# Transformer decoder layer with two attention stages and routed experts

A Trainium2 kernel in raw Bass, and a series of changes to it. Each change is traced through the code, then its result is given.

The kernel runs one decoder layer over 8 blocks of 128 tokens: 16 attention steps (8 of a first attention, 8 of a second one over `ctxs`), then grouped top-8 routing and 33 expert units per half. Each engine has its own hand-written program: `sp` issues DMAs, `pe` does matmuls and transposes into eight PSUM banks, `act` and `dve` copy those banks out and do the pointwise work, and `pool` handles side jobs in SBUF. Query and key stacks reach `qst` and `kst` partly through PSUM copies and partly through rows sent to DRAM and back. All ordering between engines comes from counted semaphores such as `q_stacked`, `qst_ready`, `rows_got` and `v_copied`, each awaited at an explicit number. Within one engine, the order is program order plus explicit waits.

## The inputs

The reference program's inputs, by name, type and shape:

~~~text
x: float32 [8, 128, 128]
ctx_1024: float32 [8, 128, 128]
mask_Bx1xSxS2_bk1: bool [8, 1, 128, 128]
L0_attn_Wq_w: float32 [128, 128]
L0_attn_Wq_b: float32 [128]
L0_attn_Wk_w: float32 [128, 128]
L0_attn_Wk_b: float32 [128]
L0_attn_Wv_w: float32 [128, 128]
L0_attn_Wv_b: float32 [128]
L0_attn_convq_w: float32 [128, 128, 3]
L0_attn_convq_b: float32 [128]
L0_attn_convk_w: float32 [128, 128, 3]
L0_attn_convk_b: float32 [128]
L0_attn_qproj_w: float32 [128, 256]
L0_attn_qproj_b: float32 [128]
L0_attn_kproj_w: float32 [128, 256]
L0_attn_kproj_b: float32 [128]
L0_attn_tau1_w: float32 [256, 1, 3]
L0_attn_tau1_b: float32 [256]
L0_attn_tau2_w: float32 [16, 256, 1]
L0_attn_tau2_b: float32 [16]
L0_attn_del1_w: float32 [256, 1, 3]
L0_attn_del1_b: float32 [256]
L0_attn_del2_w: float32 [16, 256, 1]
L0_attn_del2_b: float32 [16]
L0_attn_out_w: float32 [128, 128]
L0_attn_out_b: float32 [128]
L0_xattn_Wq: float32 [128, 128]
L0_xattn_bq: float32 [128]
L0_xattn_Wk: float32 [128, 128]
L0_xattn_bk: float32 [128]
L0_xattn_Wv: float32 [128, 128]
L0_xattn_bv: float32 [128]
L0_xattn_Wo: float32 [128, 128]
L0_xattn_bo: float32 [128]
L0_ffn_router_w: float32 [64, 128]
L0_ffn_e_bias: float32 [64]
L0_ffn_Wg: float32 [64, 128, 64]
L0_ffn_Wu: float32 [64, 128, 64]
L0_ffn_Wd: float32 [64, 64, 128]
L0_ffn_SWg: float32 [128, 128]
L0_ffn_SWu: float32 [128, 128]
L0_ffn_SWd: float32 [128, 128]
~~~

## The kernel

This version passes the check below. Parts that the changes do not touch are left out, as marked.

~~~python
from contextlib import ExitStack
import concourse.bass as bass
from concourse import mybir
F32 = mybir.dt.float32
F32R = mybir.dt.float32r
F16 = mybir.dt.float16
BF16 = mybir.dt.bfloat16
I32 = mybir.dt.int32
U8 = mybir.dt.uint8
ALU = mybir.AluOpType
ACT = mybir.ActivationFunctionType
AX = mybir.AxisListType
P = 128
B = 8
T = B * P
H, DK = 16, 8
G = 4
J = H // G
HALF = T // 2
E, I = 64, 64
PAIRS = E * I // P
GE = 8
TOP_GROUPS, TOP_K = 4, 8
ROUTE_SCALE = 2.5
EPS = 1e-5
STEPS = 2 * B
S_MAX = 2 * G
Q_PARTS, K_PARTS = (0, 1, 0), (0, 0, 1)
PER_HALF = PAIRS + 1
UNITS = 2 * PER_HALF
LAG = 3
RING = 8
ROWS = 4
FIRST = RING - ROWS
BODY = 8
LOOPS = ((8, 2), (40, 3))
SCALE = DK ** -0.5
MASKED = -1e15 / SCALE
TAKEN = -3e38
RSQRT_MAGIC = 1597463007.0
PACK_A = dict(ident=P, woT=P, ones_rows=1, wqT=P, wkT=P, wvT=P, cq=3 * P, ck=3 * P, qp1T=P, qp2T=P, kp1T=P, kp2T=P,
              tau1=6, tau1b=2, del1=6, del1b=2, tau2T=32, del2T=32,
              bq=1, bk=1, cqb=1, ckb=1, qpb=1, kpb=1, tau2b=1, bv=P, bo=P, del2b=H)
PACK_B = dict(wq=P, wk=P, wv=P, wo=P, bq=1, bk=1, bv=P, bo=P, routerT=E, e_bias=E)
def columns(pack):
    at, out = 0, {}
    for name, n in pack.items():
        out[name] = (at, at + n)
        at += n
    return out, at
def decoder_layer(nc, x, ctxT, mask, pack_a, pack_b, w3, rowsd, outT):
    cols_a, n_a = columns(PACK_A)
    cols_b, n_b = columns(PACK_B)
    with ExitStack() as ctx:
        def sb(name, shape, dt=F32):
            return ctx.enter_context(nc.sbuf_tensor(name, shape, dt))
        def sem(name):
            return ctx.enter_context(nc.semaphore(name))
        bank = [ctx.enter_context(nc.psum_tensor(f"bank{i}", [P, 512], F32)) for i in range(8)]
        split_rows = nc.dram_tensor("split_rows", (3, P, 3, T), F32, kind="Internal").ap()
        kept = cols_a["ones_rows"][1]
        SPREAD = 2 * FIRST - 2
        pa = sb("pa", [P, max(n_a, kept + SPREAD * I)])
        pb = sb("pb", [P, n_b])
        A = lambda name: pa[:, cols_a[name][0]:cols_a[name][1]]
# ... lines 66 to 110 left out
        HB, HE = B // 2, B // 2 * E
# ... lines 112 to 216 left out
        def chain(eng, step):
            count = [0]
            def link(ins):
                ins.then_inc(step, 1)
                count[0] += 1
                eng.wait_ge(step, count[0])
            return link, count
        def normalise(eng, link, n, lo, hi, fused):
            v, y, a, vh = (nwt[:, i, lo:hi] for i in range(4))
            eng.wait_ge(stats_ready, B * n + hi)
            link(eng.tensor_scalar(v, mv[:, lo:hi, 1], EPS, None, ALU.add))
            link(eng.tensor_scalar(vh, v, -0.5, None, ALU.mult))
# ... lines 229 to 237 left out
            if n > 0:
                eng.wait_ge(xT_done, 2 * n - 1 + lo // 4)
            for b in range(lo, hi):
                eng.tensor_scalar(xn[:, b, :], xres[:, b, :], mv[:, b, 0:1], nwt[:, 1, b:b + 1],
                                  ALU.subtract, ALU.mult).then_inc(xn_ready, 1)
        def add_bias(eng, bias, lo, hi, done):
            eng.wait_ge(xn_ready, done)
            eng.tensor_tensor(xres[:, lo:hi, :], xres[:, lo:hi, :],
                              bias.unsqueeze(1).broadcast_to([P, hi - lo, P]), ALU.add).then_inc(bias_added, 1)
        def wait(eng, signal, value):
            if not isinstance(value, int) or value > 0:
                eng.wait_ge(signal, value)
        def loaded(it, k):
            return 16 * it + (16 * (k // RING) + 16)
        def spread_in(it, k):
            before = k // ROWS - 1 - (1 if k > PER_HALF and k % ROWS == PER_HALF % ROWS else 0)
            return 32 * (BODY // ROWS) * it + (32 * before + 32)
        def over_units(eng, body, last, first=0):
            n = first
            for start, trips in LOOPS:
                if n <= start:
                    for k in range(n, start):
                        body(0, k)
                    with eng.Fori(0, trips) as it:
                        for k in range(start, start + BODY):
                            body(it, k)
                    n = start + BODY * trips
            for k in range(n, last):
                body(0, k)
        @block.sync
        def _(sp):
            sp.dma_start(xres[:, :, :], x.rearrange("(b p) d -> p b d", p=P)).then_inc(ld_x, 16)
            sp.dma_start(pa[:, 0:n_a], pack_a).then_inc(ld_a, 16)
            sp.dma_start(ctxs[:, :, :], ctxT.rearrange("p (b t) -> p b t", b=B)).then_inc(ld_ctx, 16)
            sp.dma_start(pb[:, :], pack_b).then_inc(ld_b, 16)
            sp.dma_start(masku[:, :, :], mask.rearrange("b q k -> q b k")).then_inc(ld_mask, 16)
            w3v = w3.rearrange("p (n m c) -> p n m c", m=3, c=P)
            for pair in range(RING):
                sp.dma_start(ring[:, pair, :, :], w3v[:, pair, :, :]).then_inc(ld_w[pair], 16)
            def put_rows(i, hl, first, parts):
                for m, a in enumerate(parts):
                    sp.dma_start(split_rows[i, :, m, P * first:T],
                                 hl[:, a, first:B, :].bitcast(F32).rearrange("p b t -> p (b t)")).then_inc(rows_put[i], 16)
            def get_rows(i, st, lo, hi, quarters):
                src = split_rows[i].rearrange("(g j d) m t -> j (d m) g t", g=G, j=J)
                for j in quarters:
                    sp.dma_start(st[32 * j + S_MAX:32 * j + 32, :, lo:hi, :].bitcast(F32).rearrange("p g b t -> p g (b t)"),
                                 src[j, :, :, P * lo:P * hi]).then_inc(rows_got[i + (1 if i == 2 and lo else 0)], 16)
            def move_rows(s):
                if s == 1:
                    sp.wait_ge(khi_ready, 2)
                    sp.wait_ge(klo_ready, 2)
                    put_rows(0, khl[0], 4, K_PARTS)
                if s == 2:
                    sp.wait_ge(qhi_ready, 2)
                    sp.wait_ge(qlo_ready, 2)
                    put_rows(1, qhl, 4, Q_PARTS)
                    sp.wait_ge(rows_put[0], 48)
                    sp.wait_ge(kst_filled, 1)
                    get_rows(0, kst[0], 4, B, range(J))
                if s == 3:
                    sp.wait_ge(rows_put[1], 48)
                    sp.wait_ge(qst_cleared, 1)
                    get_rows(1, qst, 4, B, range(J))
                if s == 4:
                    sp.wait_ge(khi_ready, 4)
                    sp.wait_ge(klo_ready, 4)
                    put_rows(2, khl[1], 0, K_PARTS)
                if s == 5:
                    sp.wait_ge(rows_put[2], 48)
                    sp.wait_ge(kst_filled, 2)
                    get_rows(2, kst[1], 0, 4, range(J))
                if s == 6:
                    get_rows(2, kst[1], 4, B, range(2))
                if s == 7:
                    get_rows(2, kst[1], 4, B, range(2, J))
            sp.wait_ge(rows_ready, 3)
            for s in range(1, STEPS):
                n, b = s // B, s % B
                if s < 4:
                    sp.wait_ge(kst_ready, G)
                elif s < B:
                    sp.wait_ge(rows_got[0], 64)
                else:
                    sp.wait_ge(rows_got[2 + b // 4], 64)
                wait(sp, scored, G * (s - 1))
                for j in range(J):
# ... lines 325 to 327 left out
            def load(it, k):
                n, pair = BODY * it + k, BODY * it + k % PER_HALF
                if not isinstance(it, int) or n < UNITS:
                    sp.wait_ge(wlogu_ready, n + (1 - RING))
                    sp.wait_ge(wlod_ready, n + (1 - RING))
                    src = w3v[:, pair, :, :] if isinstance(it, int) else w3v[:, bass.ds(pair, 1), :, :]\
                        .rearrange("p o m c -> p (o m) c")
                    sp.dma_start(ring[:, k % RING, :, :], src).then_inc(ld_w[k % RING], 16)
                kc = k - ROWS
                c = kc // PER_HALF
                if kc == PER_HALF + 1:
                    rows_out(1)
                if kc != PER_HALF:
                    sp.wait_ge(gate_scaled, BODY * it + (kc + 1 - ROWS))
                    e0 = 2 * BODY * it + (2 * (kc - PER_HALF * c) - 2)
                    for r in range(2):
                        src = rowsd[c, bass.ds(e0 + r, 1), :] if not isinstance(it, int) else rowsd[c, e0 + r:e0 + r + 1, :]
                        sp.dma_start(spread[I * r:I * r + I, kc % ROWS, :, :].rearrange("p b t -> p (b t)"),
                                     src.broadcast_to([I, HALF])).then_inc(ld_c[kc % ROWS], 16)
            def rows_out(c):
                sp.wait_ge(rowsT_copied, c + 1)
                sp.dma_start(rowsd[c, :, :], coef_rows[:, c, :]).then_inc(rows_stored, 16)
                sp.wait_ge(rows_stored, 16 * (c + 1))
# ... lines 351 to 357 left out
        def _(pe):
            def half(t, c, shift=1):
                return t[:, 4 * c:4 * c + 4, shift:shift + P]
            def mm(out, lhsT, rhs, start=True, stop=True):
                return pe.matmul(out, lhsT, rhs, start=start, stop=stop)
            def turn_inputs(n, c, out):
                for b in range(4 * c, 4 * c + 4):
                    pe.wait_ge(xn_ready, B * n + b + 1)
                    last = pe.transpose(out[:, P * (b % 4):P * (b % 4) + P], xn[:, b, :], ident)
                last.then_inc(xT_done, 1)
            def stack(out, m, hl, c, g, signal):
                mm(out[:, :], pick[:, m, g, :], hl[:, 0, 4 * c:4 * c + 4, :], True, False)
                mm(out[:, :], pick[:, m + 1, g, :], hl[:, 1, 4 * c:4 * c + 4, :], False, True).then_inc(signal, 1)
            pe.wait_ge(ld_a, 16)
            for n, (conv_w, proj, bias) in enumerate((("cq", "qp2T", "cqb"), ("ck", "kp2T", "ckb"))):
                for k in range(3):
# ... lines 374 to 403 left out
            for c in range(2):
                mm(bank[1 + c][:, :], Bw("wk"), ctxs[:, 4 * c:4 * c + 4, :]).then_inc(k2_done, 1)
            def values(n, c, out):
                for b in range(4 * c, 4 * c + 4):
                    last = mm(out[:, P * (b % 4):P * (b % 4) + P], xnT[:, b, 1:1 + P] if n == 0 else ctxs[:, b, :],
                              A("wvT") if n == 0 else Bw("wv"))
                last.then_inc(v_done, 1)
# ... lines 411 to 423 left out
            for b in range(B):
                for r in range(2):
                    last = mm(bank[3][:, H * b:H * b + H], conv[:, 2 + r, b, :], pa[:, d0 + H * r:d0 + H * r + H],
                              r == 0, r == 1)
            last.then_inc(delta_done, 1)
            def second_values(c):
                wait(pe, v_copied, 2 * c + 1)
                values(1, c, bank[7])
            def scores(s, g):
# ... lines 433 to 437 left out
                elif g == 0:
                    pe.wait_ge(kbd_ready[s % 2], 16 * J * ((s + 1) // 2))
                    if s == 4:
                        pe.wait_ge(rows_got[1], 64)
                if n == 1 and b % 4 == 0:
                    pe.wait_ge(qst_odd if g % 2 else qst_ready, (0 if g % 2 else G) + 2 * (b // 4) + g // 2 + 1)
                wait(pe, maxed, i - 1)
                out = bank[i % 2]
# ... lines 446 to 480 left out
            def turn_out(s):
                pe.wait_ge(o_copied, s + 1)
                wait(pe, residual, s)
                for g in range(G):
                    last = pe.transpose(bank[6][:, P * g:P * g + P], oT[:, g, :], ident)
                last.then_inc(o_turned, 1)
            def turn_on(s):
                pe.wait_ge(normed, s + 1)
                pe.transpose(bank[6][:, 0:P], on[:, :, :].rearrange("p h d -> p (h d)"), ident)\
                    .then_inc(on_turned, 1)
            def project(s):
                pe.wait_ge(on_copied, s + 1)
                mm(bank[6][:, P:2 * P], onT[:, :], A("woT") if s < B else Bw("wo")).then_inc(projected, 1)
            def second_inputs(c):
                pe.wait_ge(v_copied, 4)
                pe.wait_ge(qst_ready, G + 2 * c)
                turn_inputs(1, c, bank[7])
            def second_queries(c):
                pe.wait_ge(xT_copied, 3 + c)
                mm(bank[7][:, :], Bw("wq"), half(xnT, c)).then_inc(q_done, 1)
            def second_stack(c, g):
                pe.wait_ge(qlo_ready, 3 + c)
                if g == 2:
                    pe.wait_ge(qst_ready, G + 2 * c + 1)
                if g == 3:
                    pe.wait_ge(qst_odd, 2 * c + 1)
                stack(bank[7 - 2 * (g % 2)], 0, qhl, c, g, q_stacked)
            r0, r1 = cols_b["routerT"]
            def router_scores(c, out):
                pe.wait_ge(x3T_ready, c + 1)
                for b in range(4 * c, 4 * c + 4):
                    last = mm(out[:, E * (b % 4):E * (b % 4) + E], xnT[:, b, 1:1 + P], pb[:, r0:r1])
                last.then_inc(logits_done, 1)
# ... lines 514 to 523 left out
            for s in range(STEPS + 1):
# ... lines 525 to 542 left out
                if s == 0:
                    pe.wait_ge(klo_ready, 4)
                    pe.wait_ge(khi_ready, 4)
                    pe.wait_ge(delta_sum, 1)
                if s == 1:
                    pe.wait_ge(v_copied, 1)
                    pe.wait_ge(bank4_zeroed, 1)
                    pe.wait_ge(values_scaled, 1)
                if s == B - 2:
# ... lines 552 to 594 left out
            def accumulate_residual(b):
                pe.wait_ge(residual, B + b + 1)
                pe.matmul(bank[b // 4][:, P * (b % 4):P * (b % 4) + P], xres[:, b, :], ident,
                          start=(b % 4 == 0), stop=False, skip_group_check=True)
# ... lines 599 to 609 left out
            def turn_coefficients(c):
                pe.wait_ge(coef_ready, c + 1)
                for b in range(4):
                    last = pe.transpose(bank[6 - 5 * c][0:E, P * b:P * b + P], coef[:, b, :], ident)
                last.then_inc(rowsT_done, 1)
            pe.wait_ge(xhi_ready, 1)
            pe.wait_ge(xlo_ready, 1)
            pe.wait_ge(exped, G * STEPS)
            pe.wait_ge(o_copied, STEPS)
            products(0, 0)
            turn_on(STEPS - 1)
            products(0, 1)
            project(STEPS - 1)
            pe.wait_ge(maxed, G * STEPS)
            for b in range(4):
                accumulate_residual(b)
            def unit(it, k):
                n, p = BODY * it + k, k % 2
                peeled = isinstance(it, int)
                if peeled and n == 1:
                    products(0, 2)
                    products(0, 3)
                    pe.wait_ge(residual, STEPS)
                    turn_coefficients(0)
                    products(0, 4)
# ... lines 635 to 678 left out
        def _(act):
            def half(t, c, shift=0):
                return t[:, 4 * c:4 * c + 4, shift:shift + P]
            def four(b):
                return bank[b][:, :].rearrange("p (b t) -> p b t", b=4)
            def copy_inputs(n, c, b):
                act.wait_ge(xT_done, 2 * n + c + 1)
                act.activation(half(xnT, c, 1), four(b), ACT.Copy).then_inc(xT_copied, 1)
# ... lines 687 to 690 left out
            def first_taps(n, w, bias):
                for r in range(2):
                    w0, b0 = cols_a[w][0] + 3 * r, cols_a[bias][0] + r
                    act.activation(conv[:, 2 * n + r, :, :], xnT[:, :, 0:P], ACT.Identity,
                                   bias=pa[:, b0:b0 + 1], scale=pa[:, w0:w0 + 1]).then_inc(conv_part, 1)
            def gelu(n):
                for r in range(2):
                    act.wait_ge(conv_done, 2 * n + r + 1)
                    act.activation(conv[:, 2 * n + r, :, :], conv[:, 2 * n + r, :, :], ACT.Gelu).then_inc(gelu_done, 1)
            def biased(dst, n, bias, banks):
                for c in range(2):
                    act.wait_ge(in_done, 2 * n + c + 1)
                    act.activation(half(dst, c, 1), four(banks[c]), ACT.Identity, bias=A(bias)).then_inc(in_copied, 1)
            def high_keys(n, c, b, bias):
                act.activation(half(khl[n][:, 0, :, :], c), four(b), ACT.Identity, bias=bias).then_inc(khi_ready, 1)
            def stacked_keys(n, c, g, b=7):
                act.wait_ge(k_stacked, G * (2 * n + c) + g + 1)
                act.activation(half(kst[n][:, g, :, :], c), four(b), ACT.Identity,
                               bias=key_rows[:, g:g + 1]).then_inc(kst_ready, 1)
            act.wait_ge(ld_a, 16)
            act.wait_ge(xT_copied, 2)
            first_taps(0, "tau1", "tau1b")
# ... lines 713 to 720 left out
            def high_queries(c):
                act.wait_ge(q_ready, c + 1)
                act.activation(half(qhl[:, 0, :, :], c), half(qc, c), ACT.Copy).then_inc(qhi_ready, 1)
# ... lines 724 to 741 left out
            high_queries(1)
            act.wait_ge(delta_sum, 1)
            act.activation(edelta[:, :, :], edelta[:, :, :], ACT.Sigmoid).then_inc(delta_ready, 1)
            act.wait_ge(delta_ready, 1)
            act.activation(edelta[:, :, :], edelta[:, :, :], ACT.Exp).then_inc(delta_ready, 1)
            def copy_o(s):
                act.wait_ge(pv_done, G * s + G)
                wait(act, o_turned, s)
                act.activation(oT[:, :, :].rearrange("p g t -> p (g t)"), bank[4][:, :], ACT.Copy)\
                    .then_inc(o_copied, 1)
            def copy_on(s):
                act.wait_ge(on_turned, s + 1)
                wait(act, projected, s)
                act.activation(onT[:, :], bank[6][:, 0:P], ACT.Copy).then_inc(on_copied, 1)
            def exponential(s, g):
                i = G * s + g
                act.wait_ge(scoredT, i + 1)
                wait(act, pv_done, i - 7)
                act.activation(probs[:, i % 8, :, :].rearrange("p j t -> p (j t)"), bank[2 + i % 2][:, :],
                               ACT.Exp, scale=SCALE).then_inc(exped, 1)
            def queries_with_max(s):
                act.wait_ge(max_turned, s + 1)
                wait(act, scoredT, G * (s - 1))
                for j in range(J - 1 if s < B else 2):
                    r = slice(32 * j, 32 * j + 32)
                    last = act.activation(qbd[r, s % 2, :, j, :], bank[5][r, :].rearrange("p (g t) -> p g t", g=G),
                                          ACT.Copy)
                last.then_inc(qbd_high, 1)
            def expert_inputs(c, b):
                act.wait_ge(xT_done, 4 + c + 1)
                act.activation(half(xnT, c, 1), four(b), ACT.Copy).then_inc(x3T_ready, 1)
                act.activation(xhl[:, 0, HALF * c:HALF * c + HALF].rearrange("p (b t) -> p b t", b=4),
                               four(b), ACT.Copy).then_inc(xhi_ready, 1)
            def router_scores(c):
                act.wait_ge(logits_done, c + 1)
                act.activation(sc[:, 4 * c:4 * c + 4, :].rearrange("p b e -> p (b e)"), bank[7 - 6 * c][:, 0:HE],
                               ACT.Sigmoid).then_inc(scores_ready, 1)
            def high_gate_up(it, k):
                act.wait_ge(ld_w[k % RING], loaded(it, k))
                act.activation(whigu[:, k % 4, :, :], ring[:, k % RING, 0:2, :], ACT.Copy).then_inc(whigu_ready, 1)
            def high_down(it, k):
                act.wait_ge(ld_w[k % RING], loaded(it, k))
                act.activation(whid[:, k % 4, :], ring[:, k % RING, 2, :], ACT.Copy).then_inc(whid_ready, 1)
            def second_stacked(c, g):
                act.wait_ge(q_stacked, G * (1 + c) + g + 1)
                act.activation(half(qst[:, g, :, :], c), four(7), ACT.Copy).then_inc(qst_ready, 1)
            for s in range(STEPS + 1):
                inputs, making = {6: 0, 10: 1}.get(s), {7: 0, 11: 1}.get(s)
                if s < STEPS:
                    queries_with_max(s)
                if making is not None:
                    act.wait_ge(q_done, 3 + making)
                    act.activation(half(qhl[:, 0, :, :], making), four(7), ACT.Identity, bias=Bw("bq"))\
                        .then_inc(qhi_ready, 1)
                if s == STEPS - 1:
                    act.wait_ge(logits_done, 1)
                    act.activation(sc[:, 0:HB, :], bank[7][:, 0:HE].rearrange("p (b e) -> p b e", b=HB), ACT.Exp,
                                   scale=-1.0).then_inc(scores_ready, 1)
                if s >= 1:
                    copy_o(s - 1)
                if s < STEPS:
                    exponential(s, 0)
                    exponential(s, 1)
                if making is not None:
                    second_stacked(making, 0)
                if s < STEPS:
                    exponential(s, 2)
                if making is not None:
                    second_stacked(making, 2)
                if s < STEPS:
                    exponential(s, 3)
                if inputs is not None:
                    copy_inputs(1, inputs, 7)
                if s == STEPS - 2:
                    expert_inputs(0, 7)
                if s >= 1:
                    copy_on(s - 1)
            def unit(it, k):
                n, p = BODY * it + k, k % 2
                peeled = isinstance(it, int)
                act.wait_ge(gate_done, n + 1)
                out = sg[:, 4 * p:4 * p + 4, :] if peeled and n < FIRST else four(2 + p)
                act.activation(out, four(2 + p), ACT.Silu).then_inc(silu_done, 1)
                if not peeled or FIRST - 2 <= n < UNITS - 2:
# ... lines 826 to 843 left out
            def copy_rows(c, b):
                act.wait_ge(rowsT_done, c + 1)
                act.activation(coef_rows[:, c, :], bank[b][0:E, :], ACT.Copy).then_inc(rowsT_copied, 1)
            def high_product(it, k):
                act.wait_ge(h_done, BODY * it + (k + 1))
                wait(act, down_done, BODY * it + (k - 3))
                act.activation(hhi[:, k % 4, :].rearrange("p (b t) -> p b t", b=4), hx[k % 4],
                               ACT.Copy).then_inc(hhi_ready, 1)
# ... lines 852 to 856 left out
        def _(dve):
            link, steps = chain(dve, dve_step)
            def stats_of(b):
                link(dve.bn_stats(stats[:, b, :], xres[:, b, :]))
                dve.bn_aggr(mv[:, b, :], stats[:, b, :]).then_inc(stats_ready, 1)
            def half(t, c, shift=0):
                return t[:, 4 * c:4 * c + 4, shift:shift + P]
            def four(b):
                return bank[b][:, :].rearrange("p (b t) -> p b t", b=4)
            dve.wait_ge(ld_x, 16)
            for b in range(B):
                dve.bn_stats(stats[:, b, :], xres[:, b, :]).then_inc(dve_step, 1)
            steps[0] += B
            dve.wait_ge(dve_step, steps[0])
            for b in range(B):
                dve.bn_aggr(mv[:, b, :], stats[:, b, :]).then_inc(stats_ready, 1)
            normalise(dve, link, 0, 0, B, True)
            dve.wait_ge(ld_a, 16)
            t0 = cols_a["tau2T"][0]
            dve.tensor_copy(tau2r[:, :, :, :].rearrange("p r h d -> p (r h) d"),
                            pa[:, t0:t0 + 2 * H].unsqueeze(2).broadcast_to([P, 2 * H, DK])).then_inc(const_ready, 1)
            for n, (dst, proj) in enumerate(((foldq, "qp1T"), (foldk, "kp1T"))):
                dve.wait_ge(folded, n + 1)
                link(dve.tensor_copy(dst[:, :, :].rearrange("p k o -> p (k o)"), bank[2 + n][:, 0:3 * P]))
                dve.tensor_tensor(dst[:, 1, :], dst[:, 1, :], A(proj), ALU.add).then_inc(fold_copied, 1)
            for n, bias in enumerate(("qpb", "kpb")):
                dve.tensor_tensor(foldb[:, n:n + 1], bank[4][:, n:n + 1], A(bias), ALU.add).then_inc(fold_copied, 1)
            def later_taps(n, w):
                for r in range(2):
                    w0 = cols_a[w][0] + 3 * r
                    dve.wait_ge(conv_part, 2 * n + r + 1)
                    y = conv[:, 2 * n + r, :, :]
                    link(dve.scalar_tensor_tensor(out=y, in0=xnT[:, :, 1:1 + P], scalar=pa[:, w0 + 1:w0 + 2],
                                                  in1=y, op0=ALU.mult, op1=ALU.add))
                    dve.scalar_tensor_tensor(out=y, in0=xnT[:, :, 2:2 + P], scalar=pa[:, w0 + 2:w0 + 3],
                                             in1=y, op0=ALU.mult, op1=ALU.add).then_inc(conv_done, 1)
            dve.wait_ge(xT_copied, 2)
            later_taps(0, "tau1")
            later_taps(1, "del1")
            dve.tensor_reduce(key_rows[:, :].unsqueeze(2).unsqueeze(3),
                              ident.rearrange("p (j m c) -> p m j c", j=J, c=2)[:, 0:G, :, :], AX.XY, ALU.add)\
                .then_inc(dve_step, 1)
            steps[0] += 1
            for at in range(3):
                for m in (Q_PARTS[at], 2 + K_PARTS[at]):
                    rows = pick[:, m, :, :].rearrange("p g r -> p (g r)").rearrange("p (h r) -> p h r", h=H)
                    dve.wait_ge(rows_ready, 3)
                    last = dve.tensor_copy(rows[:, :, S_MAX:32].rearrange("p h (d a) -> p h a d", a=3)[:, :, at, :],
                                           ident.rearrange("p (h d) -> p h d", h=H))
            last.then_inc(picks_ready, 1)
            dve.tensor_copy(identb[:, :], ident).then_inc(dve_step, 1)
            dve.tensor_copy(identr[:, :], ident).then_inc(dve_step, 1)
            steps[0] += 2
            def values(n, c, bias, b0):
                dve.wait_ge(v_done, 2 * n + c + 1)
                for b in range(4 * c, 4 * c + 4):
                    last = dve.tensor_tensor(
                        vs[n][:, b, :, 0:DK],
                        bank[b0][:, P * (b % 4):P * (b % 4) + P].rearrange("p (h d) -> p h d", h=H),
                        bias.rearrange("p (h d) -> p h d", h=H), ALU.add)
                last.then_inc(v_copied, 1)
            for c in range(2):
                dve.wait_ge(q_done, c + 1)
                dve.wait_ge(tau_ready, c + 1)
                dve.scalar_tensor_tensor(out=half(qc, c), in0=four(5 + c), scalar=foldb[:, 0:1], in1=half(tauT, c),
                                         op0=ALU.add, op1=ALU.mult).then_inc(q_ready, 1)
            def low_queries(n, c):
                dve.wait_ge(qhi_ready, 2 * n + c + 1)
                dve.tensor_tensor(half(qhl[:, 1, :, :], c), half(qc, c), half(qhl[:, 0, :, :], c).bitcast(F32),
                                  ALU.subtract).then_inc(qlo_ready, 1)
            def low_keys(n, c, b, bias):
                dve.wait_ge(khi_ready, 2 * n + c + 1)
                dve.scalar_tensor_tensor(out=half(khl[n][:, 1, :, :], c), in0=four(b), scalar=bias,
                                         in1=half(khl[n][:, 0, :, :], c).bitcast(F32), op0=ALU.add,
                                         op1=ALU.subtract).then_inc(klo_ready, 1)
            dve.wait_ge(fold_copied, 4)
# ... lines 933 to 937 left out
            for g in range(G):
                dve.wait_ge(q_stacked, g + 1)
                dve.tensor_copy(half(qst[:, g, :, :], 0), four(5 + g % 2)).then_inc(qst_ready, 1)
            low_keys(1, 1, 2, Bw("bk"))
# ... lines 942 to 946 left out
            low_queries(0, 1)
            def maximum(s, g):
                i = G * s + g
                dve.wait_ge(scored, i + 1)
                dve.tensor_reduce(rawmax[:, s % 2, g, :].unsqueeze(2), bank[i % 2][:, :].rearrange("p (j k) -> p j k", j=J),
                                  AX.X, ALU.max, negate=True).then_inc(maxed, 1)
            def split_max(s):
                dve.wait_ge(maxed, G * s + G)
                wait(dve, max_turned, s)
                cols = negmax[:, :].rearrange("p (j m c) -> p m j c", j=J, c=2)[:, 0:G, :, :]
                link(dve.tensor_copy(cols[:, :, :, 0:1], rawmax[:, s % 2, :, :].unsqueeze(3)))
                dve.tensor_tensor(cols[:, :, :, 1:2], rawmax[:, s % 2, :, :].unsqueeze(3),
                                  cols[:, :, :, 0:1].bitcast(F32), ALU.subtract).then_inc(max_split, 1)
            def queries_with_max(s):
                dve.wait_ge(max_turned, s + 1)
                wait(dve, scoredT, G * (s - 1))
                for j in range(J - 1 if s < B else 2, J):
                    r = slice(32 * j, 32 * j + 32)
                    last = dve.tensor_copy(qbd[r, s % 2, :, j, :], bank[5][r, :].rearrange("p (g t) -> p g t", g=G))
                last.then_inc(qbd_ready, 1)
# ... lines 967 to 973 left out
            def add_residual(s):
                b = s % B
                dve.wait_ge(projected, s + 1)
                dve.wait_ge(bias_added, 1 if s < B else 2 + b // 4)
                dve.tensor_tensor(xres[:, b, :], xres[:, b, :], bank[6][:, P:2 * P], ALU.add).then_inc(residual, 1)
                dve.wait_ge(residual, s + 1)
                stats_of(b)
            def low_gate_up(it, k):
                dve.wait_ge(whigu_ready, BODY * it + (k + 1))
                dve.tensor_tensor(wlogu[:, k % 4, :, :], ring[:, k % RING, 0:2, :], whigu[:, k % 4, :, :].bitcast(F32),
                                  ALU.subtract).then_inc(wlogu_ready, 1)
            def note(ins):
                ins.then_inc(dve_step, 1)
                steps[0] += 1
            NG = HB * GE
            taken = [HE]
            def scratch(n):
                taken[0] += n
                return flat_k[:, taken[0] - n:taken[0]]
# ... lines 993 to 997 left out
            def first_sigmoids():
                dve.wait_ge(scores_ready, 1)
                link(dve.tensor_scalar(sc[:, 0:HB, :], sc[:, 0:HB, :], 1.0, None, ALU.add))
                link(dve.reciprocal(sc[:, 0:HB, :], sc[:, 0:HB, :]))
            def score_with_bias(c):
                dve.wait_ge(scores_ready, c + 1)
                link(dve.tensor_tensor(sfc[:, :, :, :].rearrange("p b g e -> p b (g e)"), sc[:, half_of(c), :],
                                       Bw("e_bias").unsqueeze(1).broadcast_to([P, HB, E]), ALU.add))
            s8 = sfc[:, :, :, :].rearrange("p b g e -> p (b g) e")
            def first_round(c):
                note(dve.tensor_tensor(a4, s8[:, :, 0:4], s8[:, :, 4:8], ALU.max))
                link(dve.tensor_tensor(b4, s8[:, :, 0:4], s8[:, :, 4:8], ALU.min))
            def later_round(i):
                hi, lo = (a4, b4) if i == 0 else (rounds[0][1][0], rounds[0][1][3])
                width, (nh, t1, t2, nl) = rounds[i]
                note(dve.tensor_tensor(t1, hi[:, :, 0:width], hi[:, :, width:2 * width], ALU.min))
                note(dve.tensor_tensor(t2, lo[:, :, 0:width], lo[:, :, width:2 * width], ALU.max))
                link(dve.tensor_tensor(nh, hi[:, :, 0:width], hi[:, :, width:2 * width], ALU.max))
                link(dve.tensor_tensor(nl, t1, t2, ALU.max))
            def last_round():
                later_round(1)
                hi, lo = rounds[1][1][0], rounds[1][1][3]
                link(dve.tensor_tensor(gs, hi[:, :, 0].rearrange("p (b g) -> p b g", g=GE),
                                       lo[:, :, 0].rearrange("p (b g) -> p b g", g=GE), ALU.add))
            def last_rounds(c):
                later_round(0)
                last_round()
            f2 = lambda i: gcmp[:, i, :, :, :].rearrange("p b g f -> p b (g f)")
            def compare_groups(c):
                other = gs.unsqueeze(2).broadcast_to([P, HB, GE, GE])
                own = gs.unsqueeze(3).broadcast_to([P, HB, GE, GE])
                note(dve.tensor_tensor(gcmp[:, 0, :, :, :], other, own, ALU.is_gt))
                link(dve.tensor_tensor(gcmp[:, 1, :, :, :], other, own, ALU.is_equal))
            def rank_groups(c):
                dve.wait_ge(ones_ready, 3 + GE)
                lowb = low[:, :, :].rearrange("p g f -> p (g f)").unsqueeze(1).broadcast_to([P, HB, GE * GE])
                link(dve.tensor_tensor(f2(2), f2(1), lowb, ALU.mult))
                link(dve.tensor_tensor(f2(0), f2(0), f2(2), ALU.add))
            def mask_groups(c):
                link(dve.tensor_reduce(rank, gcmp[:, 0, :, :, :].rearrange("p b g f -> p (b g) f"), AX.X, ALU.add))
                link(dve.scalar_tensor_tensor(out=masked[:, :, :].rearrange("p b (g e) -> p (b g) e", g=GE),
                                              in0=rank.unsqueeze(2).broadcast_to([P, NG, E // GE]),
                                              scalar=TOP_GROUPS - 0.5, in1=s8, op0=ALU.is_lt, op1=ALU.mult))
            def pick_eight(c):
                for b in range(HB):
                    dve.max(top8[:, b, :], masked[:, b, :]).then_inc(dve_step, 1)
                steps[0] += HB
                dve.wait_ge(dve_step, steps[0])
                for b in range(HB):
                    dve.match_replace(replaced[:, b, :], top8[:, b, :], masked[:, b, :], TAKEN).then_inc(dve_step, 1)
                steps[0] += HB
                dve.wait_ge(dve_step, steps[0])
            def keep_scores(c):
                wait(dve, rowsT_done, c)
                link(dve.scalar_tensor_tensor(out=coef[:, :, :], in0=replaced[:, :, :], scalar=TAKEN / 2,
                                              in1=sc[:, half_of(c), :], op0=ALU.is_lt, op1=ALU.mult))
            def sum_scores(c):
                link(dve.tensor_reduce(wsum, coef[:, :, :], AX.X, ALU.add))
                link(dve.tensor_scalar(wsum, wsum, 1e-20, None, ALU.add))
                link(dve.reciprocal(wsum, wsum))
            def coefficients(c):
                dve.scalar_tensor_tensor(out=coef[:, :, :], in0=coef[:, :, :], scalar=ROUTE_SCALE,
                                         in1=wsum.unsqueeze(2).broadcast_to([P, HB, E]), op0=ALU.mult,
                                         op1=ALU.mult).then_inc(coef_ready, 1)
            def second_stacked(c, g):
                dve.wait_ge(q_stacked, G * (1 + c) + g + 1)
                dve.tensor_copy(half(qst[:, g, :, :], c), four(5)).then_inc(qst_odd, 1)
            dve.wait_ge(rows_ready, 3)
            dve.wait_ge(ones_ready, 3)
            dve.wait_ge(delta_done, 1)
            dve.tensor_tensor(edelta[:, :, :], bank[3][:, 0:B * H].rearrange("p (b h) -> p b h", b=B),
                              A("del2b").unsqueeze(1).broadcast_to([P, B, H]), ALU.add).then_inc(delta_sum, 1)
            maximum(0, 0)
            maximum(0, 1)
            values(0, 0, A("bv"), 6)
            maximum(0, 2)
            maximum(0, 3)
            values(0, 1, A("bv"), 4)
            dve.wait_ge(v_copied, 2)
            dve.memset(bank[4][:, :], 0.0).then_inc(bank4_zeroed, 1)
            for s in range(STEPS + 1):
                ahead = s + 1 < STEPS
                early = ahead and s not in (7, 11)
                if s < STEPS:
                    split_max(s)
                if early:
                    maximum(s + 1, 0)
                if s < STEPS:
                    queries_with_max(s)
                if early:
                    maximum(s + 1, 1)
                if s in (2, 3):
                    values(1, s - 2, Bw("bv"), 7)
                if ahead and not early:
                    c = 0 if s == 7 else 1
                    dve.wait_ge(qhi_ready, 3 + c)
                    dve.scalar_tensor_tensor(out=half(qhl[:, 1, :, :], c), in0=four(7), scalar=Bw("bq"),
                                             in1=half(qhl[:, 0, :, :], c).bitcast(F32), op0=ALU.add,
                                             op1=ALU.subtract).then_inc(qlo_ready, 1)
                if s >= 2:
                    add_residual(s - 2)
                if early:
                    maximum(s + 1, 2)
                    maximum(s + 1, 3)
                elif ahead:
                    second_stacked(c, 1)
                    maximum(s + 1, 0)
                    maximum(s + 1, 1)
                    second_stacked(c, 3)
                if s == STEPS - 1:
                    first_sigmoids()
                if s == STEPS:
                    last_round()
                if s >= 1:
                    norm(s - 1)
                if s == STEPS - 1:
                    score_with_bias(0)
                    first_round(0)
                    later_round(0)
                if ahead and not early:
                    maximum(s + 1, 2)
                    maximum(s + 1, 3)
            compare_groups(0)
            rank_groups(0)
            mask_groups(0)
            add_residual(STEPS - 1)
            def early_product(n):
                p = n % 2
# ... lines 1126 to 1131 left out
            def early_coefficients(n):
                dve.wait_ge(gate_scaled, n + 1)
                dve.wait_ge(coefb_done, n)
                dve.tensor_tensor(hx[n], hx[n], four(6 + n % 2), ALU.mult).then_inc(h_done, 1)
# ... lines 1136 to 1176 left out
            SECOND_ROUTER = {8: score_with_bias, 10: first_round, 12: last_rounds, 14: compare_groups, 16: rank_groups,
# ... lines 1178 to 1184 left out
        def _(pool):
# ... lines 1186 to 1197 left out
            for g in range(1, GE):
                pool.memset(low[:, g, 0:g], 1.0).then_inc(ones_ready, 1)
            pool.wait_ge(ld_a, 16)
            add_bias(pool, A("bo"), 0, B, B)
            pool.wait_ge(ld_mask, 16)
            pool.tensor_scalar(maskb[:, :, :], masku[:, :, :], MASKED, None, ALU.mult).then_inc(mask_ready, 1)
            link, steps = chain(pool, pool_step)
            pool.wait_ge(delta_ready, 2)
            pool.wait_ge(v_copied, 2)
            v0 = vs[0][:, :, :, :].rearrange("p b h d -> p (b h) d")
            pool.tensor_tensor(v0, v0, edelta[:, :, :].rearrange("p b h -> p (b h)").unsqueeze(2)
                               .broadcast_to([P, B * H, DK + 1]), ALU.mult).then_inc(values_scaled, 1)
            pool.wait_ge(picks_ready, 1)
            for n, first in ((0, 4), (1, 0)):
                pool.tensor_copy(kst[n][:, :, first:B, :].rearrange("p g b t -> p g (b t)"),
                                 key_rows[:, :].unsqueeze(2).broadcast_to([P, G, T - P * first])).then_inc(kst_filled, 1)
            pool.wait_ge(exped, G)
            pool.wait_ge(qbd_ready, 1)
            pool.wait_ge(bias_added, 1)
            pool.tensor_copy(sel[:, :, :], ident[0:E, 0:SPREAD].unsqueeze(2).broadcast_to([E, SPREAD, I])).then_inc(sel_ready, 1)
            pool.wait_ge(sel_ready, 1)
            pool.wait_ge(ld_b, 16)
# ... lines 1220 to 1229 left out
            def low_down(it, k):
                pool.wait_ge(whid_ready, BODY * it + (k + 1))
                pool.tensor_tensor(wlod[:, k % 4, :], ring[:, k % RING, 2, :], whid[:, k % 4, :].bitcast(F32),
                                   ALU.subtract).then_inc(wlod_ready, 1)
# ... lines 1234 to 1256 left out
def kernel(**inputs):
# ... lines 1258 to 1296 left out
    args = [nc.dram_tensor(k, v.shape, mybir.dt.from_np(v.dtype), kind="ExternalInput").ap() for k, v in arrays.items()]
    outT = nc.dram_tensor("outT", (P, T), F32, kind="ExternalOutput").ap()
    rowsd = nc.dram_tensor("coefficient_rows", (2, E, HALF), F32, kind="Internal").ap()
# ... lines 1300 to 1303 left out
~~~

## The check

Each version is built for the chip and then run in the instruction-level simulator with its race detector on. The run must end, and the outputs must be finite and agree with the reference within bounds. A version can fail by a data race (a PSUM bank conflict among them), a semaphore race, a deadlock, NaN or inf, wrong values, a read of memory that it has not written, or a refusal by the build. The simulator fills memory that was never written with NaN and refuses most reads of bytes that still belong to an earlier tile.

## Change 1, to the kernel above

~~~diff
--- before.py
+++ after.py
@@ -1060,7 +1060,7 @@
                                          in1=wsum.unsqueeze(2).broadcast_to([P, HB, E]), op0=ALU.mult,
                                          op1=ALU.mult).then_inc(coef_ready, 1)
             def second_stacked(c, g):
-                dve.wait_ge(q_stacked, G * (1 + c) + g + 1)
+                dve.wait_ge(q_stacked, G * (2 + c) + g + 1)
                 dve.tensor_copy(half(qst[:, g, :, :], c), four(5)).then_inc(qst_odd, 1)
             dve.wait_ge(rows_ready, 3)
             dve.wait_ge(ones_ready, 3)
~~~

The change raises the `q_stacked` value awaited in the `dve` version of `second_stacked` by `G` and leaves the `act` version alone. Two things are to be checked: whether `bank[5]` holds the stack of the given `g` when it is copied into `qst`, and whether `q_stacked` can reach the new value while `second_stack` and `scores` wait on `qst_odd`.

`second_stack` writes to `bank[7 - 2 * (g % 2)]`, so g = 1 and g = 3 share `bank[5]`. After the four early stacks, (0, 1) brings `q_stacked` to 6 and (0, 3) would bring it to 8. The `dve` copy for (0, 1) now awaits 4 * 2 + 1 + 1 = 10, the number belonging to c = 1, g = 1. The right stack is in `bank[5]` from count 6, but the copy is not released by it.

`act` still awaits 5 for (0, 0), copies, and raises `qst_ready` to 5. That frees `second_stack(0, 2)`, so `q_stacked` becomes 7. `second_stack(0, 3)` then cannot pass `pe.wait_ge(qst_odd, 2 * c + 1)`, which is 1, and `scores(8, 1)` awaits the same value.

The first `qst_odd` increment is the one on the `dve` copy for (0, 1), which is parked at 10 against a count of 7. Stacks with c = 1 also need `qlo_ready` 4, which `dve` signals only at s = 11, behind the same wait. `pe` waits for `dve` and `dve` for `pe`, so the kernel deadlocks.

Verdict: it deadlocks.

Result: the version deadlocked.

~~~text
DeadlockException: Deadlock detected!
simulate(): machine quiescent with 22 timeline(s) still parked — deadlock:
  core 0 I-1338: parked on SemWait { wait: SyncWait { sync_type: semaphore, id: 147, ant_name: Some("qst_odd"), wait_mode: sem_ge_imm, wait_value: Some(1), wait_reg: None }, receive_overhead_ns: 12 }
  core 0 I-158: parked on SemWait { wait: SyncWait { sync_type: semaphore, id: 165, ant_name: Some("scored"), wait_mode: sem_ge_imm, wait_value: Some(36), wait_reg: None }, receive_overhead_ns: 0 }
  core 0 I-2869: parked on SemWait { wait: SyncWait { sync_type: semaphore, id: 171, ant_name: Some("scoredT"), wait_mode: sem_ge_imm, wait_value: Some(32), wait_reg: None }, receive_overhead_ns: 4 }
[cut]
~~~

## Change 2, to the kernel above

~~~diff
--- before.py
+++ after.py
@@ -282,7 +282,7 @@
                 src = split_rows[i].rearrange("(g j d) m t -> j (d m) g t", g=G, j=J)
                 for j in quarters:
                     sp.dma_start(st[32 * j + S_MAX:32 * j + 32, :, lo:hi, :].bitcast(F32).rearrange("p g b t -> p g (b t)"),
-                                 src[j, :, :, P * lo:P * hi]).then_inc(rows_got[i + (1 if i == 2 and lo else 0)], 16)
+                                 src[j, :, :, P * lo:P * hi]).then_inc(rows_got[i], 16)
             def move_rows(s):
                 if s == 1:
                     sp.wait_ge(khi_ready, 2)
~~~

The change makes `get_rows` count every transfer on `rows_got[i]`, so that both halves of `kst[1]` increment `rows_got[2]`. Two things are to be checked: whether 64 on `rows_got[2]` means that the first half of `kst[1]` has landed, and whether each `rows_got[2 + b // 4]` wait on `sp` names a semaphore that reaches 64.

`move_rows(5)` calls `get_rows(2, kst[1], 0, 4, range(J))`: four transfers of 16, worth 64 on `rows_got[2]`. `move_rows(6)` and `move_rows(7)` each issue two more with `lo` = 4. Under the new index these four also count on `rows_got[2]`, for a total of 128. Neither branch waits on `rows_got[2]` before issuing. The first wait for it is `sp.wait_ge(rows_got[2 + b // 4], 64)` at s = 8, where b = 0.

The Trainium skill's page "DMA: Bandwidth & Descriptors" says that completion is not FIFO per issuing engine, and that when DMAs in flight share a semaphore, a later one's increments can fill an earlier one's count. So 64 out of a possible 128 can include increments of second-half transfers while rows of the first half of `kst[1]` are still missing. The wait does not identify what landed, which is a semaphore race.

There is a second fault: at b = 4 to 7 the wait names `rows_got[3]`, whose increments the new index has moved away. That wait begins at s = 12, so the race at s = 8 is met first.

Verdict: it fails with a semaphore race.

Result: the version failed with a semaphore race.

~~~text
SemaphoreRace: SP (I-145) waits for semaphore $156 rows_got2 >= 64, which can be met by SP (I-124) (incremented it to 16), SP (I-125) (incremented it to 32), SP (I-126) (incremented it to 48), SP (I-127) (incremented it to 64) and also by SP (I-134) (incremented it to 80), SP (I-135) (incremented it to 96), SP (I-142) (incremented it to 112), SP (I-143) (incremented it to 128): on hardware the wait may pass after either.
~~~

## Change 3, to the kernel above

~~~diff
--- before.py
+++ after.py
@@ -1067,18 +1067,17 @@
             dve.wait_ge(delta_done, 1)
             dve.tensor_tensor(edelta[:, :, :], bank[3][:, 0:B * H].rearrange("p (b h) -> p b h", b=B),
                               A("del2b").unsqueeze(1).broadcast_to([P, B, H]), ALU.add).then_inc(delta_sum, 1)
-            maximum(0, 0)
-            maximum(0, 1)
+            for g in range(G):
+                maximum(0, g)
+            split_max(0)
             values(0, 0, A("bv"), 6)
-            maximum(0, 2)
-            maximum(0, 3)
             values(0, 1, A("bv"), 4)
             dve.wait_ge(v_copied, 2)
             dve.memset(bank[4][:, :], 0.0).then_inc(bank4_zeroed, 1)
             for s in range(STEPS + 1):
                 ahead = s + 1 < STEPS
                 early = ahead and s not in (7, 11)
-                if s < STEPS:
+                if 1 <= s < STEPS:
                     split_max(s)
                 if early:
                     maximum(s + 1, 0)
~~~

The change groups the four `maximum(0, g)` calls and `split_max(0)` ahead of both `values(0, ...)` calls, and starts the loop's `split_max` at step 1. Two things are to be checked: whether `pe` can finish all the scores of step 0 before `v_copied` and `bank4_zeroed` are signalled, and whether `bank[6]` and `bank[4]` keep the values products until `values` reads them.

`scores` throttles itself with `wait(pe, maxed, i - 1)`: for `i` = 0 to 3 that asks for -1, 0, 1 and 2, and `wait` skips the first two. Each `maximum(0, g)` awaits `scored` g + 1 and raises `maxed` to g + 1, so calling the four in a row feeds these waits. `split_max(0)` awaits `maxed` 4, from its own engine, and its `max_turned` value 0 is skipped. `pe` asks for `v_copied` 1 and `bank4_zeroed` 1 together under `if s == 1:`; `second_values(0)` also asks for `v_copied` 1, but for a product that `dve` reads at s = 2. Before the edit the zeroing already followed `maximum(0, 3)`, which needs `scored` 4, so all step-0 scores already lie ahead of that branch.

`values` awaits `v_done` 1 and 2 before reading `bank[6]` and `bank[4]`. Step-0 scores use `bank[i % 2]`, banks 0 and 1. `turn_out(0)` rewrites `bank[6]` after `o_copied` 1, hence after `pv_done` 4 and the zeroing that `pe` awaited. The memset of `bank[4]` follows `dve.wait_ge(v_copied, 2)`. With the loop's calls for 1 to 15, `split_max` still runs 16 times, once per step.

Verdict: it passes the check.

Result: the version passed the check.
